# First attention layer: residual update moved from the Vector engine to accumulating DMAs on the Pool queue, with a second ELU buffer and the Pool scatter loop interleaved

A Trainium2 kernel in raw Bass, reviewed for correctness before it was run.

## The reference

~~~python
import numpy as np
import jax
import jax.numpy as jnp
def _softmax(x, axis=-1):
    return jax.nn.softmax(x, axis=axis)
def _gelu(x):
    return jax.nn.gelu(x, approximate=True)
def _silu(x):
    return jax.nn.silu(x)
def _sigmoid(x):
    return jax.nn.sigmoid(x)
def _layernorm(x, axis=-1, eps=1e-05):
    m = jnp.mean(x, axis=axis, keepdims=True)
    v = jnp.var(x, axis=axis, keepdims=True)
    return (x - m) / jnp.sqrt(v + eps)
def _scatter_add(tgt, idx, src, axis=0):
    return tgt.at[idx].add(src)
def _segment_sum(src, seg, n):
    return jax.ops.segment_sum(src, seg, n)
kernel_name = 'mk_adj_ffn_d2_adj_r2_6a599c'
def setup_inputs(seed: int=0):
    np.random.seed(seed)
    _w = jnp.asarray
    def _rec_inputs():
        import jax
        import jax.numpy as jnp
        _gk = jax.random.key(seed)
        x = -0.0005207 + 1.001 * jax.random.normal(jax.random.fold_in(_gk, 1), (128, 128, 128), jnp.float32)
        _w = (1.0 + jnp.arange(128, dtype=jnp.float32)) ** (-0.5)
        _w = _w / _w.mean()
        _pij = jnp.clip(0.0625 * _w[:, None] * _w[None, :], 0.0, 1.0)
        _a = jax.random.uniform(jax.random.fold_in(_gk, 2), (128, 128, 128)) < _pij
        adj = _a.astype(jnp.int32)
        return (x, adj)
    x, adj = _rec_inputs()
    def _L0_gnn_setup():
        import jax, jax.numpy as jnp
        import numpy as np
        B, N, F_IN, F_OUT = (1, 4096, 128, 128)
        ALPHA = 0.2
        NEG_INF = -9000000000000000.0
        key = jax.random.key(seed)
        ks = jax.random.split(key, 8)
        feat = jax.random.normal(ks[0], (B, N, F_IN), dtype=jnp.float32)
        adj = jax.random.randint(ks[1], (B, N, N), 0, 2, dtype=jnp.int32)
        s = 1.414 * (6.0 / (F_IN + F_OUT)) ** 0.5
        W = jax.random.uniform(ks[2], (F_IN, F_OUT), minval=-s, maxval=s, dtype=jnp.float32)
        a_1 = jax.random.normal(ks[3], (F_OUT, 1), dtype=jnp.float32) * 0.1
        a_2 = jax.random.normal(ks[4], (F_OUT, 1), dtype=jnp.float32) * 0.1
        a_12 = jax.random.normal(ks[5], (F_OUT, F_OUT), dtype=jnp.float32) * (1.0 / F_OUT ** 0.5)
        W_1 = jax.random.uniform(ks[6], (F_IN, F_OUT), minval=-s, maxval=s, dtype=jnp.float32)
        W_2 = jax.random.uniform(ks[7], (F_IN, F_OUT), minval=-s, maxval=s, dtype=jnp.float32)
        return {'feat': feat, 'adj': adj, 'W': W, 'a_1': a_1, 'a_2': a_2, 'a_12': a_12, 'W_1': W_1, 'W_2': W_2}
    _L0_gnn_all = _L0_gnn_setup()
    _L0_gnn_in = {k: v for k, v in _L0_gnn_all.items() if k in ('W', 'a_1', 'a_2', 'a_12', 'W_1', 'W_2')}
    del _L0_gnn_all
    def _L0_ffn_setup():
        import math
        import jax, jax.numpy as jnp
        import numpy as np
        CAPACITY_FACTOR = 1.25
        key = jax.random.key(seed)
        ks = jax.random.split(key, 5)
        B, L, D, F, E = (8, 4096, 128, 512, 8)
        h = jax.random.normal(ks[0], (B, L, D), dtype=jnp.float32)
        gate_w = jax.random.normal(ks[1], (D, E), dtype=jnp.float32) * 0.02
        gate_b = jnp.zeros((E,), dtype=jnp.float32)
        w1 = jax.random.normal(ks[2], (E, D, F), dtype=jnp.float32) * (1.0 / math.sqrt(D))
        b1 = jnp.zeros((E, F), dtype=jnp.float32)
        w2 = jax.random.normal(ks[3], (E, F, D), dtype=jnp.float32) * (1.0 / math.sqrt(F))
        b2 = jnp.zeros((E, D), dtype=jnp.float32)
        return {'h': h, 'gate_w': gate_w, 'gate_b': gate_b, 'w1': w1, 'b1': b1, 'w2': w2, 'b2': b2}
    _L0_ffn_all = _L0_ffn_setup()
    _L0_ffn_in = {k: v for k, v in _L0_ffn_all.items() if k in ('gate_w', 'gate_b', 'w1', 'b1', 'w2', 'b2')}
    del _L0_ffn_all
    def _L1_gnn_setup():
        import jax, jax.numpy as jnp
        import numpy as np
        NEG_INF = -1000000000000.0
        ALPHA = 0.2
        key = jax.random.key(seed)
        k1, k2, k3, k4, k5 = jax.random.split(key, 5)
        B, N, Cin, Cout = (8, 1024, 128, 128)
        x = jax.random.normal(k1, (B, N, Cin), dtype=jnp.float32)
        mask = jax.random.randint(k2, (B, N, N), 0, 2, dtype=jnp.int32)
        W = jax.random.normal(k3, (Cout, Cin), dtype=jnp.float32) * Cin ** (-0.5)
        a = jax.random.normal(k4, (2, Cout), dtype=jnp.float32) * Cout ** (-0.5)
        bias = jax.random.normal(k5, (Cout,), dtype=jnp.float32)
        return {'x': x, 'mask': mask, 'W': W, 'a': a, 'bias': bias}
    _L1_gnn_all = _L1_gnn_setup()
    _L1_gnn_in = {k: v for k, v in _L1_gnn_all.items() if k in ('W', 'a', 'bias')}
    del _L1_gnn_all
    def _L1_ffn_setup():
        import jax, jax.numpy as jnp
        import numpy as np
        B, N, D = (16, 2048, 128)
        NUM_EXPERTS, TOP_K, HEADS = (4, 2, 4)
        N_EDGES = 524288
        LN_EPS = 1e-05
        def _layernorm(x, g, b):
            mu = x.mean(-1, keepdims=True)
            var = ((x - mu) ** 2).mean(-1, keepdims=True)
            return (x - mu) * jax.lax.rsqrt(var + LN_EPS) * g + b
        def _forward(x, edge_index, W_gat, att_src, att_dst, b_gat, ln_gamma, ln_beta, W1, b1, W2, b2):
            Bc, Nc, Dc = x.shape
            M = Bc * Nc
            x_flat = x.reshape(M, Dc)
            h = (x_flat @ W_gat).reshape(M, HEADS, NUM_EXPERTS)
            loops = jnp.arange(M, dtype=edge_index.dtype)
            src = jnp.concatenate([edge_index[0], loops])
            dst = jnp.concatenate([edge_index[1], loops])
            a_src = (h * att_src).sum(-1)
            a_dst = (h * att_dst).sum(-1)
            e = jax.nn.leaky_relu(a_src[src] + a_dst[dst], negative_slope=0.2)
            e_max = jax.ops.segment_max(e, dst, num_segments=M)
            ee = jnp.exp(e - e_max[dst])
            denom = jax.ops.segment_sum(ee, dst, num_segments=M)
            alpha = ee / (denom[dst] + 1e-16)
            msg = h[src] * alpha[:, :, None]
            agg = jax.ops.segment_sum(msg, dst, num_segments=M).reshape(M, HEADS * NUM_EXPERTS) + b_gat
            scores = _layernorm(agg, ln_gamma, ln_beta).reshape(M, HEADS, NUM_EXPERTS).mean(1)
            scores = scores.reshape(Bc, Nc, NUM_EXPERTS)
            topk_s, topk_i = jax.lax.top_k(scores, TOP_K)
            w = jax.nn.softmax(topk_s, axis=-1)
            out = jnp.zeros_like(x)
            for ei in range(NUM_EXPERTS):
                g = jnp.where(topk_i == ei, w, 0.0).sum(-1)
                hh = jax.nn.gelu(x @ W1[ei] + b1[ei], approximate=False)
                out = out + g[..., None] * (hh @ W2[ei] + b2[ei])
            return out
        key = jax.random.key(seed)
        ks = jax.random.split(key, 8)
        s = 0.05
        return {'x': jax.random.normal(ks[0], (B, N, D), jnp.float32), 'W_gat': jax.random.normal(ks[1], (D, HEADS * NUM_EXPERTS), jnp.float32) * s, 'att_src': jax.random.normal(ks[2], (HEADS, NUM_EXPERTS), jnp.float32) * s, 'att_dst': jax.random.normal(ks[3], (HEADS, NUM_EXPERTS), jnp.float32) * s, 'b_gat': jnp.zeros((HEADS * NUM_EXPERTS,), jnp.float32), 'ln_gamma': jnp.ones((HEADS * NUM_EXPERTS,), jnp.float32), 'ln_beta': jnp.zeros((HEADS * NUM_EXPERTS,), jnp.float32), 'W1': jax.random.normal(ks[4], (NUM_EXPERTS, D, 2 * D), jnp.float32) * s, 'b1': jnp.zeros((NUM_EXPERTS, 2 * D), jnp.float32), 'W2': jax.random.normal(ks[5], (NUM_EXPERTS, 2 * D, D), jnp.float32) * s, 'b2': jnp.zeros((NUM_EXPERTS, D), jnp.float32), 'edge_index': jax.random.randint(ks[6], (2, N_EDGES), 0, B * N, jnp.int32)}
    _L1_ffn_all = _L1_ffn_setup()
    _L1_ffn_in = {k: v for k, v in _L1_ffn_all.items() if k in ('W_gat', 'att_src', 'att_dst', 'b_gat', 'ln_gamma', 'ln_beta', 'W1', 'b1', 'W2', 'b2', 'edge_index')}
    del _L1_ffn_all
    return {'x': x, 'adj': adj, 'L0_gnn_W': _L0_gnn_in['W'], 'L0_gnn_a_1': _L0_gnn_in['a_1'], 'L0_gnn_a_2': _L0_gnn_in['a_2'], 'L0_gnn_a_12': _L0_gnn_in['a_12'], 'L0_gnn_W_1': _L0_gnn_in['W_1'], 'L0_gnn_W_2': _L0_gnn_in['W_2'], 'L0_ffn_gate_w': _L0_ffn_in['gate_w'], 'L0_ffn_gate_b': _L0_ffn_in['gate_b'], 'L0_ffn_w1': _L0_ffn_in['w1'], 'L0_ffn_b1': _L0_ffn_in['b1'], 'L0_ffn_w2': _L0_ffn_in['w2'], 'L0_ffn_b2': _L0_ffn_in['b2'], 'L1_gnn_W': _L1_gnn_in['W'], 'L1_gnn_a': _L1_gnn_in['a'], 'L1_gnn_bias': _L1_gnn_in['bias'], 'L1_ffn_W_gat': _L1_ffn_in['W_gat'], 'L1_ffn_att_src': _L1_ffn_in['att_src'], 'L1_ffn_att_dst': _L1_ffn_in['att_dst'], 'L1_ffn_b_gat': _L1_ffn_in['b_gat'], 'L1_ffn_ln_gamma': _L1_ffn_in['ln_gamma'], 'L1_ffn_ln_beta': _L1_ffn_in['ln_beta'], 'L1_ffn_W1': _L1_ffn_in['W1'], 'L1_ffn_b1': _L1_ffn_in['b1'], 'L1_ffn_W2': _L1_ffn_in['W2'], 'L1_ffn_b2': _L1_ffn_in['b2'], 'L1_ffn_edge_index': _L1_ffn_in['edge_index']}
def reference(x, adj, L0_gnn_W, L0_gnn_a_1, L0_gnn_a_2, L0_gnn_a_12, L0_gnn_W_1, L0_gnn_W_2, L0_ffn_gate_w, L0_ffn_gate_b, L0_ffn_w1, L0_ffn_b1, L0_ffn_w2, L0_ffn_b2, L1_gnn_W, L1_gnn_a, L1_gnn_bias, L1_ffn_W_gat, L1_ffn_att_src, L1_ffn_att_dst, L1_ffn_b_gat, L1_ffn_ln_gamma, L1_ffn_ln_beta, L1_ffn_W1, L1_ffn_b1, L1_ffn_W2, L1_ffn_b2, L1_ffn_edge_index):
    import jax
    import jax.numpy as jnp
    def _L0_gnn_ref(feat, adj, W, a_1, a_2, a_12, W_1, W_2):
        import jax, jax.numpy as jnp
        import numpy as np
        B, N, F_IN, F_OUT = (1, 4096, 128, 128)
        ALPHA = 0.2
        NEG_INF = -9000000000000000.0
        h = jnp.matmul(feat, W)
        Ax = jnp.matmul(h, a_1)
        Ay = jnp.matmul(h, a_2)
        A_xy = jnp.matmul(jnp.matmul(h, a_12), jnp.swapaxes(h, 1, 2))
        logits = jnp.swapaxes(Ax, 1, 2) + Ay + A_xy
        e = jax.nn.leaky_relu(logits, negative_slope=ALPHA)
        e = jnp.where(adj > 0, e, NEG_INF)
        attention = jax.nn.softmax(e, axis=-1)
        h_prime = jnp.matmul(attention, feat)
        h_out = jnp.matmul(feat, W_1) + jnp.matmul(h_prime, W_2)
        return jax.nn.elu(h_out)
    def _L0_ffn_ref(h, gate_w, gate_b, w1, b1, w2, b2):
        import math
        import jax, jax.numpy as jnp
        import numpy as np
        CAPACITY_FACTOR = 1.25
        B, L, D = h.shape
        E = gate_w.shape[1]
        T = B * L
        C = max(1, math.ceil(CAPACITY_FACTOR * T / E))
        x = h.reshape(T, D)
        logits = x @ gate_w + gate_b
        probs = jax.nn.softmax(logits, axis=-1)
        idx = jnp.argmax(probs, axis=-1)
        prb = jnp.take_along_axis(probs, idx[:, None], axis=1)[:, 0]
        one_hot = jax.nn.one_hot(idx, E, dtype=jnp.float32)
        pos = (jnp.cumsum(one_hot, axis=0) * one_hot).sum(-1).astype(jnp.int32) - 1
        kept = pos < C
        pos_safe = jnp.where(kept, pos, C)
        buf = jnp.zeros((E, C, D), dtype=h.dtype).at[idx, pos_safe].set(x, mode='drop')
        hmid = jax.nn.relu(jnp.einsum('ecd,edf->ecf', buf, w1) + b1[:, None, :])
        ybuf = jnp.einsum('ecf,efd->ecd', hmid, w2) + b2[:, None, :]
        pos_g = jnp.minimum(pos, C - 1)
        y_tok = ybuf[idx, pos_g] * (prb * kept)[:, None]
        y = y_tok.reshape(B, L, D)
        y = jnp.nan_to_num(y, nan=0.0, posinf=10000.0, neginf=-10000.0)
        return y
    def _L1_gnn_ref(x, mask, W, a, bias):
        import jax, jax.numpy as jnp
        import numpy as np
        NEG_INF = -1000000000000.0
        ALPHA = 0.2
        hidden = jnp.einsum('bni,oi->bno', x, W)
        av = jnp.einsum('bno,ko->bnk', hidden, a)
        attn1, attn2 = (av[..., 0], av[..., 1])
        attn = attn1[:, :, None] + attn2[:, None, :]
        attn = jax.nn.leaky_relu(attn, negative_slope=ALPHA)
        attn = jnp.where(mask > 0, attn, attn + NEG_INF)
        attn = jax.nn.softmax(attn, axis=-1)
        out = jnp.einsum('bnm,bmo->bno', attn, hidden) + bias
        return out
    def _L1_ffn_ref(x, W_gat, att_src, att_dst, b_gat, ln_gamma, ln_beta, W1, b1, W2, b2, edge_index):
        import jax, jax.numpy as jnp
        import numpy as np
        B, N, D = (16, 2048, 128)
        NUM_EXPERTS, TOP_K, HEADS = (4, 2, 4)
        N_EDGES = 524288
        LN_EPS = 1e-05
        def _layernorm(x, g, b):
            mu = x.mean(-1, keepdims=True)
            var = ((x - mu) ** 2).mean(-1, keepdims=True)
            return (x - mu) * jax.lax.rsqrt(var + LN_EPS) * g + b
        def _forward(x, edge_index, W_gat, att_src, att_dst, b_gat, ln_gamma, ln_beta, W1, b1, W2, b2):
            Bc, Nc, Dc = x.shape
            M = Bc * Nc
            x_flat = x.reshape(M, Dc)
            h = (x_flat @ W_gat).reshape(M, HEADS, NUM_EXPERTS)
            loops = jnp.arange(M, dtype=edge_index.dtype)
            src = jnp.concatenate([edge_index[0], loops])
            dst = jnp.concatenate([edge_index[1], loops])
            a_src = (h * att_src).sum(-1)
            a_dst = (h * att_dst).sum(-1)
            e = jax.nn.leaky_relu(a_src[src] + a_dst[dst], negative_slope=0.2)
            e_max = jax.ops.segment_max(e, dst, num_segments=M)
            ee = jnp.exp(e - e_max[dst])
            denom = jax.ops.segment_sum(ee, dst, num_segments=M)
            alpha = ee / (denom[dst] + 1e-16)
            msg = h[src] * alpha[:, :, None]
            agg = jax.ops.segment_sum(msg, dst, num_segments=M).reshape(M, HEADS * NUM_EXPERTS) + b_gat
            scores = _layernorm(agg, ln_gamma, ln_beta).reshape(M, HEADS, NUM_EXPERTS).mean(1)
            scores = scores.reshape(Bc, Nc, NUM_EXPERTS)
            topk_s, topk_i = jax.lax.top_k(scores, TOP_K)
            w = jax.nn.softmax(topk_s, axis=-1)
            out = jnp.zeros_like(x)
            for ei in range(NUM_EXPERTS):
                g = jnp.where(topk_i == ei, w, 0.0).sum(-1)
                hh = jax.nn.gelu(x @ W1[ei] + b1[ei], approximate=False)
                out = out + g[..., None] * (hh @ W2[ei] + b2[ei])
            return out
        return _forward(x, edge_index, W_gat, att_src, att_dst, b_gat, ln_gamma, ln_beta, W1, b1, W2, b2)
    x = x + _L0_gnn_ref(_layernorm(x, axis=-1), adj, L0_gnn_W, L0_gnn_a_1, L0_gnn_a_2, L0_gnn_a_12, L0_gnn_W_1, L0_gnn_W_2)
    x = x + _L0_ffn_ref(_layernorm(x, axis=-1), L0_ffn_gate_w, L0_ffn_gate_b, L0_ffn_w1, L0_ffn_b1, L0_ffn_w2, L0_ffn_b2)
    x = x + _L1_gnn_ref(_layernorm(x, axis=-1), adj, L1_gnn_W, L1_gnn_a, L1_gnn_bias)
    x = x + _L1_ffn_ref(_layernorm(x, axis=-1), L1_ffn_W_gat, L1_ffn_att_src, L1_ffn_att_dst, L1_ffn_b_gat, L1_ffn_ln_gamma, L1_ffn_ln_beta, L1_ffn_W1, L1_ffn_b1, L1_ffn_W2, L1_ffn_b2, L1_ffn_edge_index)
    return x
_drawn_inputs = setup_inputs
def setup_inputs(seed=0):
    import zlib
    import numpy as np
    out = dict(_drawn_inputs(seed))
    spreads = {'L0_ffn_gate_b': (0.0, 0.1),
     'L0_ffn_b1': (0.0, 0.8),
     'L0_ffn_b2': (0.0, 0.8),
     'L1_ffn_b_gat': (0.0, 0.1),
     'L1_ffn_ln_gamma': (1.0, 0.6),
     'L1_ffn_ln_beta': (0.0, 0.1),
     'L1_ffn_b1': (0.0, 0.478),
     'L1_ffn_b2': (0.0, 0.1)}
    factors = {'L0_gnn_a_2': 6.842, 'L1_ffn_att_src': 8.0, 'L1_ffn_att_dst': 8.0}
    for name, (base, spread) in spreads.items():
        noise = np.random.default_rng([zlib.crc32(name.encode()), seed]).standard_normal(out[name].shape)
        drawn = base * np.exp(spread * noise) if base else spread * noise
        out[name] = jnp.asarray(drawn.astype(out[name].dtype))
    for name, factor in factors.items():
        out[name] = (out[name] * factor).astype(out[name].dtype)
    return out
~~~

## The kernel before

This version passed the check below.

Parts that the change does not touch are left out, as marked.

~~~python
import math
from contextlib import ExitStack
import concourse.bass as bass
from concourse import mybir
ALU = mybir.AluOpType
ACT = mybir.ActivationFunctionType
F32 = mybir.dt.float32
BF16 = mybir.dt.bfloat16
I32 = mybir.dt.int32
U32 = mybir.dt.uint32
AX_X = mybir.AxisListType.X
P = 128
GRAPHS = NODES = FEAT = 128
PER = 4
GROUPS = GRAPHS // PER
WIDE = PER * FEAT
EPS = 1e-5
SLOPE = 0.2
TOKENS = GRAPHS * NODES
EXPERTS = 8
HIDDEN = 512
HC = HIDDEN // P
CAPACITY = (5 * TOKENS + 4 * EXPERTS - 1) // (4 * EXPERTS)
SLOT_GROUPS = CAPACITY // WIDE
EDGES = 524288
COLS = EDGES // P
LOG_COLS = COLS.bit_length() - 1
LOG_EDGES = EDGES.bit_length() - 1
NODE_BIT = TOKENS
LOG_NODES = TOKENS.bit_length() - 1
KEY_INSIDE = 1 << 28
KEY_CLAMPED = 2 << 28
KEY_DROPPED = 4 << 28
FAN = 64
SEARCHES = 2 * NODES
HEADS = 4
TOP_EXPERTS = 4
GAT = HEADS * TOP_EXPERTS
ROW = GAT + HEADS
TAB = ROW + HEADS
WINDOW = 40
PART_TILES = 16
PART = PART_TILES * P
BLOCK = 2 * PART
BLOCKS_MAX = EDGES // BLOCK + 1
UNIT = 4
UNITS = GRAPHS // UNIT
MATES = 2
PAIRS = UNIT // MATES
ALL_PAIRS = GRAPHS // MATES
TURNS = 2 * P
ADJ_SLOTS = 4
X_PARTS = 4
CLEAR = 640
SLOT = FEAT + 2
NO_TOKEN = 2 * TOKENS
ARENA = 12416
HIDDEN1 = 256
HC1 = HIDDEN1 // P
BIG = 1e30
# ... lines 61 to 64 left out
def across(ap, n):
    return bass.AP(ap.tensor, 0, [[0, P], [1, n]])
def live(n, total=GROUPS):
    return not isinstance(n, int) or 0 <= n < total
def normalise(act, out, x, rstd, shift, g):
# ... lines 70 to 73 left out
    return last
def bn(dve, stats, x, g):
    for v in range(PER):
        q = g * PER + v
        last = dve.bn_stats(stats[:, bass.ds(q, 1), :].rearrange("p o s -> p (o s)"), x[:, bass.ds(q, 1), :].rearrange("p o f -> p (o f)"))
    return last
class Norm:
    def __init__(self, sem, tag, stats, scratch, rstd, shift, before=None):
        if before is None:
            self.made, self.rooted, self.done = (sem(f"norm_{n}_{tag}") for n in ("step", "root", "done"))
# ... lines 84 to 110 left out
class SumNorm:
    def __init__(self, sem, stats, mean, scratch, rstd, shift, squares, before=None):
        if before is None:
            self.made, self.rooted, self.done = (sem(f"norm_{n}_x0") for n in ("step", "root", "done"))
# ... lines 115 to 141 left out
class Attention:
    def __init__(self, sem, layer, x, masked, stats, rstd, shift, ident, w, view, small, banks, masked_s, key_made):
        def s(name):
            return sem(f"g{layer}_{name}")
        self.first = layer == 0
        self.x, self.masked, self.stats, self.rstd, self.shift, self.ident, self.w = x, masked, stats, rstd, shift, ident, w
        self.sides = 2 if self.first else 1
        self.feat, self.featT = view(0, 2, PER, FEAT), view(1024, 2, PER, NODES)
        self.deep = 3 if self.first else 4
        self.columns = self.sides * FEAT + 1
        self.right = view(2048, self.deep, PER, self.columns)
# ... lines 153 to 155 left out
        self.probs, self.probsT = view(7696, 2, PER, NODES), view(8720, PER, NODES)
        self.out, self.under, self.grown = view(9232, PER, FEAT), view(9744, PER, FEAT), view(10256, PER, FEAT)
        self.below, self.share = small[:, 0:2 * PER].rearrange("p (u v) -> p u v", u=2), small[:, 2 * PER:3 * PER]
        self.b_featT, self.b_queries, self.b_probsT, self.b_score = (
            banks[:, k, :].rearrange("p (v i) -> p v i", v=PER) for k in (0, 0, 4, 5))
        self.b_near = banks[:, 6:8, :].rearrange("p b (w i) -> p (b w) i", w=2)
        self.b_right = banks[:, 2:2 + self.sides, :].rearrange("p b i -> p (b i)").rearrange("p (v s i) -> p v s i", v=PER, s=self.sides)
        self.normed, self.turned, self.featT_s, self.asked, self.queries_s, self.righted, self.right_s = map(
            s, ("normed", "turned", "featT", "asked", "queries", "righted", "right"))
        self.scored, self.low_s, self.score_s, self.below_s, self.exped, self.probs_turned, self.probsT_s, self.out_s = map(
            s, ("scored", "low", "score", "below", "exped", "probs_turned", "probsT", "out"))
        self.shared, self.held, self.under_s, self.grown_s, self.elu, self.updated, self.stats_s = map(
            s, ("shared", "held", "under", "grown", "elu", "updated", "stats"))
        self.masked_s = masked_s
    def act_step(self, act, n, u):
            b, a, f = n + 2, n + 3, n + 4
            if live(n):
                act.wait_ge(self.probs_turned, n + 1)
                ge(act, self.out_s, n)
                act.activation(self.probsT[:, :, :], self.b_probsT[:, :, :], ACT.Copy).then_inc(self.probsT_s, 1)
            if live(b):
                act.wait_ge(self.scored, b + 1)
                ge(act, self.score_s, b)
                act.activation(self.low[:, :, :], self.b_score[:, :, :], ACT.Copy, scale=SLOPE).then_inc(self.low_s, 1)
            if live(a):
                act.wait_ge(self.turned, a + 1)
                ge(act, self.scored, a - 1)
# ... lines 183 to 186 left out
            if live(b):
                act.wait_ge(self.below_s, b + 1)
                ge(act, self.probs_turned, b - 1)
                for v in range(PER):
                    last = act.activation(self.probs[:, (u + 2) % 2, v, :], self.score[:, (u + 2) % 2, v, :], ACT.Exp,
                                          bias=self.below[:, (u + 2) % 2, v:v + 1])
                last.then_inc(self.exped, 1)
# ... lines 194 to 231 left out
    def act_step_first(self, act, n, u):
            m, b, a, f = n - 1, n + 2, n + 3, n + 4
            if live(b):
                act.wait_ge(self.scored, b + 1)
                ge(act, self.score_s, b)
                act.activation(self.low[:, :, :], self.b_score[:, :, :], ACT.Copy, scale=SLOPE).then_inc(self.low_s, 1)
            if live(a):
                act.wait_ge(self.turned, a + 1)
# ... lines 240 to 242 left out
                act.wait_ge(self.probs_turned, n + 1)
                ge(act, self.out_s, n)
                act.activation(self.probsT[:, :, :], self.b_probsT[:, :, :], ACT.Copy).then_inc(self.probsT_s, 1)
            if live(m):
                act.wait_ge(self.held, m + 1)
                act.activation(self.under[:, :, :], self.out[:, :, :], ACT.Relu, scale=-1.0).then_inc(self.under_s, 1)
            if live(b):
                act.wait_ge(self.righted, b + 1)
                ge(act, self.held, b - 2)
                act.activation(self.right[:, b % self.deep, :, 0:2 * FEAT], self.b_right.rearrange("p v s i -> p v (s i)"), ACT.Copy).then_inc(self.right_s, 1)
            if live(m):
                act.wait_ge(self.under_s, m + 1)
                ge(act, self.updated, m)
                act.activation(self.grown[:, :, :], self.under[:, :, :], ACT.Exp, scale=-1.0).then_inc(self.grown_s, 1)
            if live(a):
                act.wait_ge(self.asked, a + 1)
                ge(act, self.scored, a - 1)
                act.activation(self.queries[:, (u + 3) % 2, :, :], self.b_queries[:, :, :], ACT.Identity, bias=self.w["key_side"]).then_inc(self.queries_s, 1)
            if live(f):
                ge(act, self.turned, f - 1)
                normalise(act, self.feat[:, (u + 4) % 2, :, :], self.x, self.rstd, self.shift, f).then_inc(self.normed, 1)
            if live(b):
                act.wait_ge(self.below_s, b + 1)
                ge(act, self.probs_turned, b - 1)
                for v in range(PER):
                    last = act.activation(self.probs[:, (u + 2) % 2, v, :], self.score[:, (u + 2) % 2, v, :], ACT.Exp,
                                          bias=self.below[:, (u + 2) % 2, v:v + 1])
                last.then_inc(self.exped, 1)
    def pe_step_first(self, pe, n, u, first, middle):
            w = self.w
            b, a = n + 2, n + 3
# ... lines 274 to 290 left out
            if live(n):
                first()
                pe.wait_ge(self.exped, n + 1)
                ge(pe, self.probsT_s, n)
# ... lines 295 to 302 left out
                ge(pe, self.right_s, a)
                for v in range(PER):
                    last = pe.matmul(self.b_right[:, v, :, :], f[:, v, :], w["other"], start=True, stop=True)
                last.then_inc(self.righted, 1)
            if live(n):
                pe.wait_ge(self.probsT_s, n + 1)
                pe.wait_ge(self.right_s, n + 1)
                ge(pe, self.held, n)
                for v in range(PER):
                    last = pe.matmul(self.b_near[:, v, 0:FEAT + 1], self.probsT[:, v, :], self.right[:, n % self.deep, v, self.near], start=True, stop=True)
                last.then_inc(self.out_s, 1)
            middle()
    def dve_held(self, dve, m):
        if not live(m):
            return
        dve.wait_ge(self.out_s, m + 1)
        dve.reciprocal(self.share[:, :].unsqueeze(2), self.b_near[:, :, FEAT:FEAT + 1]).then_inc(self.shared, 1)
        dve.wait_ge(self.shared, m + 1)
        for v in range(PER):
            if self.first:
                last = dve.scalar_tensor_tensor(self.out[:, v, :], self.b_near[:, v, 0:FEAT], self.share[:, v:v + 1], self.right[:, m % self.deep, v, 0:FEAT],
                                                ALU.mult, ALU.add)
            else:
                q = self.x[:, m * PER + v, :]
                last = dve.scalar_tensor_tensor(q, self.b_near[:, v, 0:FEAT], self.share[:, v:v + 1], q, ALU.mult, ALU.add)
        last.then_inc(self.held if self.first else self.updated, 1)
    def dve_scores(self, dve, b):
        if not live(b):
            return
        dve.wait_ge(self.low_s, b + 1)
        ge(dve, self.exped, b - 1)
        dve.tensor_tensor(self.score[:, b % 2, :, :], self.b_score[:, :, :], self.low[:, :, :], ALU.max).then_inc(self.score_s, 1)
        dve.wait_ge(self.score_s, b + 1)
        dve.tensor_reduce(self.below[:, b % 2, :], self.score[:, b % 2, :, :], AX_X, ALU.max, negate=True).then_inc(self.below_s, 1)
    def dve_biased(self, dve, a):
        if not live(a):
            return
        dve.wait_ge(self.righted, a + 1)
        ge(dve, self.out_s, a - 3)
        dve.tensor_tensor(self.right[:, a % 4, :, 0:FEAT], self.b_right[:, :, 0, :],
                          self.w["bias"].unsqueeze(1).to_broadcast([P, PER, FEAT]), ALU.add).then_inc(self.right_s, 1)
    def dve_updated(self, dve, m):
        if not live(m):
            return
        mine = self.x[:, m * PER:(m + 1) * PER, :]
        if self.first:
            dve.wait_ge(self.grown_s, m + 1)
            dve.scalar_tensor_tensor(self.out[:, :, :], self.grown[:, :, :], -1.0, self.out[:, :, :], ALU.add, ALU.max).then_inc(self.elu, 1)
            dve.wait_ge(self.elu, m + 1)
            dve.tensor_tensor(mine, mine, self.out[:, :, :], ALU.add).then_inc(self.updated, 1)
        if self.first and m % 8 != 7:
            return
        dve.wait_ge(self.updated, m + 1)
        bn(dve, self.stats, self.x, m).then_inc(self.stats_s, 1)
class Gate:
    def __init__(self, sem, x, updated, chunk, ident, weight, featT, b_featT, b_out, into, stats, squared):
        self.stats, self.squared, self.squares = stats, squared, sem("gate_squares")
        self.turned, self.featT_s, self.projected, self.kept = (sem(f"gate_{n}") for n in ("turned", "featT", "projected", "kept"))
        self.x, self.updated, self.chunk, self.ident, self.weight, self.into = x, updated, chunk, ident, weight, into
        self.featT, self.b_featT, self.b_out = featT, b_featT, b_out
    def pe_turn(self, pe, g):
        pe.wait_ge(self.updated, g + 1)
        ge(pe, self.featT_s, g)
        for v in range(PER):
            last = pe.transpose(self.b_featT[:, v, :], self.x[:, g * PER + v, :], self.ident)
        last.then_inc(self.turned, 1)
    def act_copy(self, act, g):
        act.wait_ge(self.turned, g + 1)
        ge(act, self.projected, g)
        act.activation(self.featT[:, :, :], self.b_featT[:, :, :], ACT.Copy).then_inc(self.featT_s, 1)
    def pe_project(self, pe, g):
        pe.wait_ge(self.featT_s, g + 1)
        ge(pe, self.kept, g)
        for v in range(PER):
# ... lines 377 to 382 left out
    def act_square(self, act, g):
        act.wait_ge(self.kept, g + 1)
        ge(act, self.squares, g - g // self.chunk)
        for v in range(PER):
            q = g * PER + v
            last = act.activation(self.squared[:, v, :], self.x[:, q, :], ACT.Square, bias=self.into[:, g % self.chunk * PER + v, EXPERTS:EXPERTS + 1],
                                  accum_out=self.stats[:, q, 0:1])
        last.then_inc(self.squares, 1)
class Projection:
# ... lines 392 to 424 left out
def front(nc, sem, a, x, x_in, stats, scratch, rstd, shift, masked, tab, W, fills, ident, ones, upto, row_id, wanted, counted, found,
          keys_dram, slots_dram, rows_dram, edges_dram, ids_dram, table_dram, block, ping, ids, ids_in, known, free_semaphores):
    with ExitStack() as ctx:
        def sb(name, shape, dt=F32):
            return ctx.enter_context(nc.sbuf_tensor(name, shape, dt))
        pong = sb("sort_pong", [P, COLS])
        sense, bits = sb("sort_sense", [P, 14]), sb("sort_bits", [P, 8], I32)
        zeros = sb("zeros", [P, CLEAR])
        adjacent = sb("adjacent", [P, ADJ_SLOTS, WIDE], I32)
        arena = sb("arena", [P, ARENA])
        row_ids, counts, coarse = sb("row_ids", [P, SEARCHES], U32), sb("counts", [P, SEARCHES]), sb("coarse", [P, FAN])
# ... lines 436 to 442 left out
        banks = ctx.enter_context(nc.psum_tensor("banks", [P, 8, 512], F32))
# ... lines 444 to 447 left out
        edges_in, gate_in, gat_in, gat_made, key_made, shifted_ids, part_taken = (
            sem(n) for n in ("edges_in", "gate_in", "gat_in", "gat_made", "key_made", "shifted_ids", "part_taken"))
        zeroed, slots_clear, cleared, masked_s = (sem(n) for n in ("zeroed", "slots_clear", "cleared", "masked"))
        adj_in = [sem(f"adj_in{c}") for c in range(ADJ_SLOTS)]
        made, half_ready, turned, copied, sorted_s, keys_out, ids_s, ids_out = (
            sem(f"sort_{n}") for n in ("step", "half_ready", "turned", "copied", "sorted", "keys_out", "ids", "ids_out"))
        norms = [Norm(sem, "gnn0", stats, scratch, rstd, shift)]
        first_stats = sem("first_stats")
        att0 = Attention(sem, 0, x, masked, stats, rstd, shift, ident,
                         {"bilinear": W["bilinear"][:, :], "key_side": W["key_col"][:, :], "query_side": W["query_row0"][:, :],
                          "other": W["both0"][:, :], "fill": fills[:, 0, :]}, view, att_small, banks, masked_s, key_made)
        att1 = Attention(sem, 1, x, masked, stats, rstd, shift, ident,
                         {"key_side": W["key_row1"][:, :], "query_side": W["query_row1"][:, :],
                          "bias": W["bias1"][:, :], "other": W["other1"][:, :], "fill": fills[:, 1, :]},
                         view, att_small, banks, masked_s, key_made)
        GATED, LEVELS = 8, LOG_EDGES - LOG_COLS
        CHUNKS, ROWS = GROUPS // GATED, GATED * PER
        LEAD = 3
        PROJECTED = {LEAD + g + g // GATED: g for g in range(GROUPS)}
        LAST_OF = [LEAD + (c + 1) * GATED - 1 + c for c in range(CHUNKS)]
        spare = adjacent[:, :, :].rearrange("p c f -> p (c f)").bitcast(F32)
        spare_found = found[:, :, :].rearrange("p a n -> p (a n)")
        def of(flat, lo, *shape):
            names = "abcd"[:len(shape)]
            return flat[:, lo:lo + math.prod(shape)].rearrange(f"p ({' '.join(names)}) -> p {' '.join(names)}", **dict(zip(names, shape)))
        sent_feat = view(10792, 2, PER, SLOT)
        logits, resets = view(11832, ROWS, EXPERTS + 1), view(12120, EXPERTS, ROWS + 1)
        taken, order = of(spare_found, 0, EXPERTS, ROWS + 1), of(spare_found, 264, EXPERTS)
        best, prob, first_of, kept, base = (of(spare_found, 272 + k * ROWS, ROWS) for k in range(5))
        order_i = of(spare_found, 432, EXPERTS).bitcast(I32)
        grown, work = of(row_ids[:, :].bitcast(F32), 0, ROWS, EXPERTS), of(counts[:, :], 0, ROWS, EXPERTS)
        ahead = of(spare, 1536, EXPERTS, ROWS + 1)
        signs = of(spare, 0, LEVELS, P)
        b_place = banks[:, 1, 128:128 + ROWS * EXPERTS].rearrange("p (e n) -> p e n", e=EXPERTS)
        b_centre_gate, gate_summed, gate_centred = banks[:, 1, 384:384 + EXPERTS], sem("gate_summed"), sem("gate_centred")
        gate = Gate(sem, x, att0.updated, GATED, ident, gate_w[:, :], of(spare, 1024, PER, NODES),
                    banks[:, 4, :].rearrange("p (v i) -> p v i", v=PER), banks[:, 1, 0:PER * (EXPERTS + 1)].rearrange("p (v e) -> p v e", v=PER), logits,
                    stats, of(spare, 0, PER, FEAT))
        x0_norms = []
        for c in range(CHUNKS):
            cols = slice(c * ROWS, (c + 1) * ROWS)
            x0_norms.append(SumNorm(sem, stats[:, cols, :], logits[:, :, EXPERTS], scratch[:, :, cols], rstd[:, cols], shift[:, cols], gate.squares,
                                    x0_norms[-1] if c else None))
        route, less, exped, chosen_s, ranked, placed, ordered, routed = (sem(f"route_{n}") for n in (
            "step", "less", "exp", "chosen", "ranked", "placed", "order", "done"))
        LAG, CHUNK = 12, GROUPS // 4
# ... lines 494 to 502 left out
        ROOTED_AT, BEHIND_AT = {1: 1, 9: 2, 17: 3}, {1: 1, 9: 2, 17: 3}
        tabled = sem("tabled")
        sent_normed, sent = sem("sent_normed"), (sem("sent_even"), sem("sent_odd"))
        STEPS = EXPERTS * SLOT_GROUPS
        w1, w2 = view(0, 2, HIDDEN), view(1024, 2, HC, FEAT)
        RING = 5
# ... lines 509 to 520 left out
        BATCH, SEARCH, FETCHED = 8, 8, 7
# ... lines 522 to 545 left out
        HALF, BLOCKS = COLS // 2, COLS // P
        HALVED = 4
        TURNS_AFTER = {0: (0, 1, 2, 3), 9: (4,), 10: (5, 6, 7), 19: (8,), 20: (9, 10, 11), 29: (12,), 30: (13,), 31: (14,), 32: (15,), 41: (16,),
                       42: (17,), 43: (18,), 44: (19,), 53: (20,), 54: (21,), 56: (22,), 57: (23,), 66: (24,), 67: (25,), 69: (26,), 71: (27,)}
        from_to = {}
        REPEAT = 16
        key, spread_a, spread_b = (view(k * COLS, COLS).bitcast(I32) for k in range(3))
        KEY_PARTS = ((spread_a, 2 * MATES * NODES * (UNITS - 1) << LOG_NODES), (spread_b, 2 * NODES << 6),
                     (spread_a, NODE_BIT << 16), (spread_b, 3 * NODE_BIT << LOG_NODES))
        def clears(table):
            return -(-(math.prod(table.shape) // P) // (CLEAR * REPEAT))
        def clear(sp, table, done):
# ... lines 558 to 563 left out
        def _(dve):
# ... lines 565 to 654 left out
            for g in range(GROUPS):
                if g % (GROUPS // X_PARTS) == 0:
                    dve.wait_ge(x_in[g // (GROUPS // X_PARTS)], 16)
                bn(dve, stats, x, g).then_inc(first_stats, 1)
            dve.wait_ge(first_stats, GROUPS)
            norms[0].dve_before_root(dve)
            dve.wait_ge(edges_in, 32)
# ... lines 662 to 683 left out
            def choose(c):
                L = logits[:, :, 0:EXPERTS]
# ... lines 686 to 721 left out
            for n in range(-2, LAST_OF[-1] + 3):
                if n - 1 in PROJECTED:
# ... lines 724 to 728 left out
                    gate.dve_keep(dve, g)
                    dve.wait_ge(gate.kept, g + 1)
                att0.dve_held(dve, n - 1)
                att0.dve_scores(dve, n + 2)
                if n - 1 in LAST_OF:
                    x0_norms[LAST_OF.index(n - 1)].dve_behind_root(dve)
                    choose(LAST_OF.index(n - 1))
                if n - 2 in LAST_OF:
                    place(LAST_OF.index(n - 2))
                advance(2 if n > GATED and n % 2 == 0 and n <= GROUPS else 1)
                att0.dve_updated(dve, n - 1)
                if n in LAST_OF:
                    dve.wait_ge(att0.stats_s, LAST_OF.index(n) + 1)
                    x0_norms[LAST_OF.index(n)].dve_before_root(dve)
            def combine(n):
                dve.wait_ge(came[n % 2], 16 * (n // 2 + 1))
                mine = x[:, n * PER:(n + 1) * PER, :]
                dve.tensor_tensor(mine, mine, got[:, n % 2, :, :], ALU.add).then_inc(added, 1)
                dve.wait_ge(added, n + 1)
                bn(dve, stats, x, n).then_inc(got_stats, 1)
            for level in range(LEVELS):
                step(dve.tensor_scalar(signs[:, level, :], ident, sense[:, 7 + level:8 + level], None, ALU.mult))
            join()
            for _ in sorter:
                pass
# ... lines 754 to 806 left out
            for n in range(-3, GROUPS + 1):
# ... lines 808 to 820 left out
                if n >= CHUNK and n % CHUNK == 0:
                    dve.wait_ge(att1.stats_s, n)
                    gat_norms[n // CHUNK - 1].dve_before_root(dve)
                if n > CHUNK and n % CHUNK == 1:
# ... lines 825 to 847 left out
        def _(sp):
# ... lines 849 to 854 left out
            for c in range(GROUPS):
                ge(sp, masked_s, c - ADJ_SLOTS + 1)
                sp.dma_start(adjacent[:, c % ADJ_SLOTS, :], a["adj"][:, c * WIDE:(c + 1) * WIDE]).then_inc(adj_in[c % ADJ_SLOTS], 16)
            sp.wait_ge(zeroed, 1)
            clear(sp, slots_dram, slots_clear)
# ... lines 860 to 863 left out
            for s in sent:
                sp.wait_ge(s, 8 * PER * GROUPS)
            for n in range(STEPS):
                ge(sp, res_s, n - RING + 1)
# ... lines 868 to 881 left out
            for u in (0, 1):
                sp.dma_start(ids[:, u, :], ids_v[u]).then_inc(ids_in[u], 16)
            sp.wait_ge(cleared, clears(edges_dram) * 16 + 16)
            table_v = table_dram.rearrange("(b i) c -> i b c", i=NODES)
            for c in range(GROUPS // CHUNK):
                cols = slice(c * CHUNK * PER, (c + 1) * CHUNK * PER)
                sp.wait_ge(gat.kept, (c + 1) * CHUNK)
                sp.dma_start(table_v[:, cols, :], tab[:, cols, :]).then_inc(tabled, 16)
            sp.wait_ge(tabled, 16 * (GROUPS // CHUNK))
        @block.tensor
        def _(pe):
# ... lines 893 to 909 left out
            for n in range(-3, LAST_OF[-1] + 2):
                turned_now, projected_now = PROJECTED.get(n + 1), PROJECTED.get(n)
                def first():
                    before = [g for at, g in PROJECTED.items() if at <= n]
                    if before:
# ... lines 915 to 986 left out
        def _(act):
# ... lines 988 to 996 left out
            for c, (column, shift_by, bias) in enumerate(((pong, LOG_NODES, 0), (pong, 6, 0), (pong, 16, 0), (ping, LOG_NODES, NODE_BIT))):
# ... lines 998 to 1000 left out
                act.activation(KEY_PARTS[c][0], column[:, :].bitcast(I32), ACT.Copy, bias=float(bias << shift_by),
                               scale=float(1 << shift_by)).then_inc(shifted_ids, 1)
            act.wait_ge(norms[0].done, 1)
            act.wait_ge(part_taken, len(KEY_PARTS) + 1)
            def send_rows(g):
# ... lines 1006 to 1008 left out
                if g % GATED == 0:
                    act.wait_ge(routed, g // GATED + 1)
                act.activation(sent_feat[:, g % 2, :, FEAT:SLOT], mark[:, g * PER:(g + 1) * PER, :], ACT.Copy).then_inc(sent_normed, 1)
            for n in range(-4, LAST_OF[-1] + 3):
                if n in PROJECTED:
                    if PROJECTED[n] == 0:
                        act.wait_ge(masked_s, GROUPS)
                    gate.act_copy(act, PROJECTED[n])
                att0.act_step_first(act, n, n % 4)
# ... lines 1018 to 1021 left out
                for c in range(CHUNKS):
                    if n == LAST_OF[c] + 1:
                        act.wait_ge(less, c + 1)
                        act.activation(grown[:, :, :], work[:, :, :], ACT.Exp).then_inc(exped, 1)
                    if 2 < n - LAST_OF[c] <= 2 + GATED:
                        send_rows(c * GATED + n - LAST_OF[c] - 3)
            for g in range(GROUPS - GATED, GROUPS):
                send_rows(g)
            def copy_rows(m):
# ... lines 1031 to 1033 left out
                if m >= 4:
                    act.wait_ge(res_out[m % 2], 16 * PER * ((m - 4) // 2 + 1))
                act.activation(token_of[:, m % 4, :].unsqueeze(2), rows[m % RING][:, :, FEAT:FEAT + 1], ACT.Copy, bias=float(NO_TOKEN), scale=-1.0).then_inc(token_s, 1)
            def grow(n):
                e = n // SLOT_GROUPS
# ... lines 1039 to 1065 left out
            act.wait_ge(ranked_s, 1)
            for n in range(-4, GROUPS + LAG):
                att1.act_step(act, n, n % 4)
                if n in ROOTED_AT:
                    gnn1_norms[ROOTED_AT[n]].act_root(act)
                    act.wait_ge(gnn1_norms[ROOTED_AT[n]].done, ROOTED_AT[n] + 1)
                if n > CHUNK and n % CHUNK == 1 and n // CHUNK <= len(gat_norms):
                    gat_norms[n // CHUNK - 1].act_root(act)
                    act.wait_ge(gat_norms[n // CHUNK - 1].done, n // CHUNK)
                gat.act_step(act, n - LAG, n % 4)
        @block.gpsimd
        def _(pool):
            pool.memset(zeros[:, :], 0.0).then_inc(zeroed, 1)
            flat = masked[:, :, :].rearrange("p b j -> p (b j)")
            for c in range(GROUPS):
                pool.wait_ge(adj_in[c % ADJ_SLOTS], 16 * (c // ADJ_SLOTS + 1))
                pool.tensor_scalar(flat[:, c * WIDE:(c + 1) * WIDE], adjacent[:, c % ADJ_SLOTS, :], 0, None, ALU.is_le).then_inc(masked_s, 1)
            pool.iota(order_i[:, :], [[-1, EXPERTS]], base=EXPERTS, channel_multiplier=0).then_inc(ordered, 1)
            pool.iota(mark_i[:, :], [[-NODES, GRAPHS]], base=NO_TOKEN, channel_multiplier=-1).then_inc(ordered, 1)
            pool.memset(taken[:, :, :], 0.0).then_inc(ordered, 1)
            pool.wait_ge(part_taken, len(KEY_PARTS))
            pool.memset(resets[:, :, 1:ROWS + 1], 1.0).then_inc(ordered, 1)
            pool.memset(resets[:, :, 0:1], 0.0).then_inc(ordered, 1)
            pool.sem_inc(ordered, 1)
            def load(e):
                h = e % 2
                for to, of in ((w1[:, h, :], a["w1"]), (w2[:, h, :, :], a["w2"]), (b1[:, h, :], a["b1T"])):
                    pool.dma_start(to, of[e]).then_inc(w_in[h], 16)
                pool.dma_start(b2[:, h, :], bass.AP(a["b2"].tensor, e * FEAT, [[0, 1], [1, FEAT]])).then_inc(w_in[h], 16)
            pool.wait_ge(slots_clear, clears(slots_dram) * 16)
            for n in range(GROUPS):
                if n == GROUPS - GATED:
                    pool.wait_ge(att0.out_s, GROUPS)
                    load(0)
                    load(1)
                pool.wait_ge(sent_normed, n + 1)
                for v in range(PER):
                    q = n * PER + v
                    pool.indirect_dma_start(slots_dram, bass.IndirectOffsetOnAxis(send[:, q:q + 1], 0), sent_feat[:, n % 2, v, :], None,
                                            bounds_check=EXPERTS * CAPACITY - 1, oob_is_err=False).then_inc(sent[n % 2], 16)
            pool.wait_ge(unwritten, clears(rows_dram) * 16)
            for n in range(STEPS):
                pool.wait_ge(res_s, n + 1)
                pool.wait_ge(token_s, n + 1)
                for r in range(PER):
                    pool.indirect_dma_start(rows_dram, bass.IndirectOffsetOnAxis(token_of[:, n % 4, r:r + 1], 0), res[:, n % 2, r, :], None,
                                            bounds_check=TOKENS - 1, oob_is_err=False).then_inc(res_out[n % 2], 16)
                if (n + 1) % SLOT_GROUPS == 0 and n // SLOT_GROUPS + 2 < EXPERTS:
                    load(n // SLOT_GROUPS + 2)
            pool.wait_ge(sorted_s, 1)
            pool.iota(rank_views()[3], [[1, 3 * P]], base=0, channel_multiplier=0).then_inc(span_s, 1)
            pool.wait_ge(keys_out, 16)
            free_semaphores(early)
            pool.wait_ge(ranked_s, 1)
            for n in range(SEARCHES // SEARCH):
                ge(pool, looked, n - FETCHED + 1)
                for c in range(SEARCH):
                    q = n * SEARCH + c
                    pool.indirect_dma_start(fetched[n % FETCHED][:, c, :], None, keys_dram,
                                            bass.IndirectOffsetOnAxis(row_ids[:, q:q + 1], 0)).then_inc(fetched_s[n % FETCHED], 16)
        return tabled, 16 * (GROUPS // CHUNK)
def edges_and_experts1(nc, sem, a, x, rstd, shift, node, found, counted, source_ids, row_id, table_dram, edges_dram, out, ident, ones, block, ping, ids, rows, ids_in, rows_in, known, tabled, tables):
    E = TOP_EXPERTS
    SPAN = UNIT * NODES
    ROOT_GUESS = float(0x5F3759DF)
    with ExitStack() as ctx:
        def sb(name, shape, dt=F32):
            return ctx.enter_context(nc.sbuf_tensor(name, shape, dt))
        def ps(name, shape):
            return ctx.enter_context(nc.psum_tensor(name, shape, F32))
# ... lines 1136 to 1189 left out
        def _(dve):
# ... lines 1191 to 1256 left out
            S, C = self_w[:, :, :], clamp_w[:, :, :]
# ... lines 1258 to 1286 left out
            FULL, HALF_FULL = [P, UNIT, WINDOW, HEADS], [P, PAIRS, WINDOW, HEADS]
# ... lines 1288 to 1291 left out
            A, B = agg[:, :, :], square[:, :, :]
# ... lines 1293 to 1298 left out
            def turn(came, unit, theirs, after):
# ... lines 1300 to 1334 left out
                settle()
                dve.tensor_scalar(top[:, mine, :], newtop[:, :, :], 1.0, None, ALU.mult).then_inc(scored, 1)
                take(dve, exped, 2)
                for m in range(MATES):
# ... lines 1339 to 1373 left out
                FACES = [P, UNIT, E, E]
# ... lines 1375 to 1378 left out
                settle()
                dve.tensor_tensor(w_taken[:, :, :], s4[:, :, :], per4(first[:, :]), ALU.subtract).then_inc(gap_s, 1)
                then(dve.tensor_tensor(equals[:, :, :, :], equals[:, :, :, :], earlier[:, :, :].unsqueeze(1).to_broadcast(FACES), ALU.mult))
                then(dve.tensor_tensor(ahead[:, :, :, :], ahead[:, :, :, :], equals[:, :, :, :], ALU.add))
# ... lines 1383 to 1484 left out
        def _(act):
# ... lines 1486 to 1491 left out
            act.wait_ge(prepared, marks["first_terms"])
            act.activation(self_w[:, :, :], self_w[:, :, :], ACT.Exp).then_inc(init_exp, 1)
            act.activation(clamp_w[:, :, :], clamp_w[:, :, :], ACT.Exp).then_inc(init_exp, 1)
            def send(unit):
                take(act, summed, 1)
                act.dma_start(out[:, bass.ds(unit * UNIT, UNIT), :], y[:, :, :]).then_inc(out_done, 16)
            def turn(mine, before):
                for v in range(UNIT):
                    b = mine * UNIT + v
# ... lines 1501 to 1511 left out
                take(act, scored, 1)
                act.activation(sc[:, :, :, :], sc[:, :, :, :], ACT.Exp).then_inc(exped, 1)
                act.activation(fade[:, :, :], fade[:, :, :], ACT.Exp).then_inc(exped, 1)
                take(act, gap_s, 1)
                act.activation(w_taken[:, :, :], w_taken[:, :, :], ACT.Exp, scale=1.0 / HEADS).then_inc(gap_exped, 1)
            act.wait_ge(planned, 1)
            more, rest, late = bounds(act)
# ... lines 1519 to 1567 left out
def build(nc, a, out):
    keys_dram = nc.dram_tensor("keys", (EDGES // FAN, FAN), F32).ap()
    slots_dram = nc.dram_tensor("slots", (EXPERTS * CAPACITY, SLOT), F32).ap()
    rows_dram = nc.dram_tensor("token_results", (TOKENS, FEAT), F32).ap()
    table_dram = nc.dram_tensor("node_table", (TOKENS, TAB), F32).ap()
    ids_dram = nc.dram_tensor("edge_sources", (P + 4 * PART // COLS, COLS), U32).ap()
    edges_dram = nc.dram_tensor("edge_table", (BLOCKS_MAX * BLOCK, ROW), F32).ap()
    with ExitStack() as top:
        def sem(name):
            return nc.alloc_semaphore(name)
        def keep(name, shape, dt=F32):
            return top.enter_context(nc.sbuf_tensor(name, shape, dt))
# ... lines 1580 to 1592 left out
        W = {n: keep(n, [P, k]) for n, k in (("bilinear", P), ("key_col", 1), ("query_row0", P), ("both0", 2 * P),
                                             ("query_row1", P), ("key_row1", P), ("other1", P), ("bias1", P))}
        with ExitStack() as ctx:
            def sb(name, shape, dt=F32):
                return ctx.enter_context(nc.sbuf_tensor(name, shape, dt))
# ... lines 1598 to 1600 left out
            ps = ctx.enter_context(nc.psum_tensor("setup_ps", [P, 2, 512], F32))
# ... lines 1602 to 1635 left out
            def _(dve):
                dve.wait_ge(drawn, 7)
                for c in range(2 * MATES):
                    ids = wanted[:, c * ALL_PAIRS:(c + 1) * ALL_PAIRS].bitcast(I32)
                    dve.tensor_scalar(ids, ids, LOG_NODES, KEY_CLAMPED if c % 2 else KEY_INSIDE, ALU.logical_shift_left, ALU.bitwise_or).then_inc(keyed, 1)
                dve.wait_ge(keyed, 2 * MATES)
                dve.wait_ge(prod, 3)
# ... lines 1643 to 1667 left out
_OUTS = [((GRAPHS, NODES, FEAT), "float32")]
def kernel(**inputs):
# ... lines 1670 to 1706 left out
    for name, a in laid.items():
        a = _np.ascontiguousarray(a)
        arrays[f"in_{name}_dram"] = a
        args[name] = nc.dram_tensor(f"in_{name}_dram", a.shape, _mybir.dt.from_np(a.dtype), kind="ExternalInput").ap()
    (shape, dtype), = _OUTS
    out = nc.dram_tensor("out_dram", (NODES, GRAPHS, FEAT), _mybir.dt.from_np(_np.dtype(dtype)), kind="ExternalOutput").ap()
# ... lines 1713 to 1716 left out
~~~

## The change

The residual add `x += elu(out)` of layer 0 leaves the Vector engine. VectorE now writes the ELU in place into a `grown` buffer, and the Pool queue issues a DMA with `accum_op=ALU.add` that adds the buffer into `x`. A second buffer, borrowed from adjacency slot 1 once the masks are built, lets ScalarE run one group ahead of the DMA from group 5 on. The Pool's slot scatters are interleaved with these updates, and the layer-norm statistics of each chunk's last group move to the trip where they are needed.

~~~diff
--- before.py
+++ after.py
@@ -166,8 +166,9 @@
             s, ("scored", "low", "score", "below", "exped", "probs_turned", "probsT", "out"))
         self.shared, self.held, self.under_s, self.grown_s, self.elu, self.updated, self.stats_s = map(
             s, ("shared", "held", "under", "grown", "elu", "updated", "stats"))
         self.masked_s = masked_s
+        self.growns = [self.grown, self.grown]
     def act_step(self, act, n, u):
             b, a, f = n + 2, n + 3, n + 4
             if live(n):
                 act.wait_ge(self.probs_turned, n + 1)
@@ -251,10 +252,10 @@
                 ge(act, self.held, b - 2)
                 act.activation(self.right[:, b % self.deep, :, 0:2 * FEAT], self.b_right.rearrange("p v s i -> p v (s i)"), ACT.Copy).then_inc(self.right_s, 1)
             if live(m):
                 act.wait_ge(self.under_s, m + 1)
-                ge(act, self.updated, m)
-                act.activation(self.grown[:, :, :], self.under[:, :, :], ACT.Exp, scale=-1.0).then_inc(self.grown_s, 1)
+                ge(act, self.updated, 16 * (m if m < 5 else m - 1))
+                act.activation(self.grown_of(m)[:, :, :], self.under[:, :, :], ACT.Exp, scale=-1.0).then_inc(self.grown_s, 1)
             if live(a):
                 act.wait_ge(self.asked, a + 1)
                 ge(act, self.scored, a - 1)
                 act.activation(self.queries[:, (u + 3) % 2, :, :], self.b_queries[:, :, :], ACT.Identity, bias=self.w["key_side"]).then_inc(self.queries_s, 1)
@@ -311,8 +312,15 @@
                 for v in range(PER):
                     last = pe.matmul(self.b_near[:, v, 0:FEAT + 1], self.probsT[:, v, :], self.right[:, n % self.deep, v, self.near], start=True, stop=True)
                 last.then_inc(self.out_s, 1)
             middle()
+    def grown_of(self, m):
+        return self.growns[m % 2 if m >= 4 else 0]
+    def pool_update(self, pool, m):
+        if not live(m):
+            return
+        pool.wait_ge(self.elu, m + 1)
+        pool.dma_start(self.x[:, m * PER:(m + 1) * PER, :], self.grown_of(m)[:, :, :], accum_op=ALU.add).then_inc(self.updated, 16)
     def dve_held(self, dve, m):
         if not live(m):
             return
         dve.wait_ge(self.out_s, m + 1)
@@ -343,15 +351,12 @@
                           self.w["bias"].unsqueeze(1).to_broadcast([P, PER, FEAT]), ALU.add).then_inc(self.right_s, 1)
     def dve_updated(self, dve, m):
         if not live(m):
             return
-        mine = self.x[:, m * PER:(m + 1) * PER, :]
         if self.first:
             dve.wait_ge(self.grown_s, m + 1)
-            dve.scalar_tensor_tensor(self.out[:, :, :], self.grown[:, :, :], -1.0, self.out[:, :, :], ALU.add, ALU.max).then_inc(self.elu, 1)
-            dve.wait_ge(self.elu, m + 1)
-            dve.tensor_tensor(mine, mine, self.out[:, :, :], ALU.add).then_inc(self.updated, 1)
-        if self.first and m % 8 != 7:
+            grown = self.grown_of(m)
+            dve.scalar_tensor_tensor(grown[:, :, :], grown[:, :, :], -1.0, self.out[:, :, :], ALU.add, ALU.max).then_inc(self.elu, 1)
             return
         dve.wait_ge(self.updated, m + 1)
         bn(dve, self.stats, self.x, m).then_inc(self.stats_s, 1)
 class Gate:
@@ -360,9 +365,9 @@
         self.turned, self.featT_s, self.projected, self.kept = (sem(f"gate_{n}") for n in ("turned", "featT", "projected", "kept"))
         self.x, self.updated, self.chunk, self.ident, self.weight, self.into = x, updated, chunk, ident, weight, into
         self.featT, self.b_featT, self.b_out = featT, b_featT, b_out
     def pe_turn(self, pe, g):
-        pe.wait_ge(self.updated, g + 1)
+        pe.wait_ge(self.updated, 16 * (g + 1))
         ge(pe, self.featT_s, g)
         for v in range(PER):
             last = pe.transpose(self.b_featT[:, v, :], self.x[:, g * PER + v, :], self.ident)
         last.then_inc(self.turned, 1)
@@ -459,8 +464,9 @@
         att1 = Attention(sem, 1, x, masked, stats, rstd, shift, ident,
                          {"key_side": W["key_row1"][:, :], "query_side": W["query_row1"][:, :],
                           "bias": W["bias1"][:, :], "other": W["other1"][:, :], "fill": fills[:, 1, :]},
                          view, att_small, banks, masked_s, key_made)
+        att0.growns[1] = adjacent[:, 1, :].bitcast(F32).rearrange("p (v i) -> p v i", v=PER)
         GATED, LEVELS = 8, LOG_EDGES - LOG_COLS
         CHUNKS, ROWS = GROUPS // GATED, GATED * PER
         LEAD = 3
         PROJECTED = {LEAD + g + g // GATED: g for g in range(GROUPS)}
@@ -737,8 +743,11 @@
                     place(LAST_OF.index(n - 2))
                 advance(2 if n > GATED and n % 2 == 0 and n <= GROUPS else 1)
                 att0.dve_updated(dve, n - 1)
                 if n in LAST_OF:
+                    last = (LAST_OF.index(n) + 1) * GATED - 1
+                    dve.wait_ge(att0.updated, 16 * (last + 1))
+                    bn(dve, stats, x, last).then_inc(att0.stats_s, 1)
                     dve.wait_ge(att0.stats_s, LAST_OF.index(n) + 1)
                     x0_norms[LAST_OF.index(n)].dve_before_root(dve)
             def combine(n):
                 dve.wait_ge(came[n % 2], 16 * (n // 2 + 1))
@@ -1091,10 +1100,11 @@
                 h = e % 2
                 for to, of in ((w1[:, h, :], a["w1"]), (w2[:, h, :, :], a["w2"]), (b1[:, h, :], a["b1T"])):
                     pool.dma_start(to, of[e]).then_inc(w_in[h], 16)
                 pool.dma_start(b2[:, h, :], bass.AP(a["b2"].tensor, e * FEAT, [[0, 1], [1, FEAT]])).then_inc(w_in[h], 16)
-            pool.wait_ge(slots_clear, clears(slots_dram) * 16)
-            for n in range(GROUPS):
+            def scatter(n):
+                if n == 0:
+                    pool.wait_ge(slots_clear, clears(slots_dram) * 16)
                 if n == GROUPS - GATED:
                     pool.wait_ge(att0.out_s, GROUPS)
                     load(0)
                     load(1)
@@ -1102,8 +1112,15 @@
                 for v in range(PER):
                     q = n * PER + v
                     pool.indirect_dma_start(slots_dram, bass.IndirectOffsetOnAxis(send[:, q:q + 1], 0), sent_feat[:, n % 2, v, :], None,
                                             bounds_check=EXPERTS * CAPACITY - 1, oob_is_err=False).then_inc(sent[n % 2], 16)
+            for n in range(LAST_OF[-1] + 3):
+                att0.pool_update(pool, n)
+                for c in range(CHUNKS):
+                    if 2 < n - LAST_OF[c] <= 2 + GATED:
+                        scatter(c * GATED + n - LAST_OF[c] - 3)
+            for g in range(GROUPS - GATED, GROUPS):
+                scatter(g)
             pool.wait_ge(unwritten, clears(rows_dram) * 16)
             for n in range(STEPS):
                 pool.wait_ge(res_s, n + 1)
                 pool.wait_ge(token_s, n + 1)
~~~

## The check

The check is the build for the chip, then a run in the instruction-level simulator with its race detector on. The run must end, and the outputs must be finite and agree with the reference within bounds. The ways it can end:

A. it passes
B. a data race: two accesses to the same memory (SBUF, PSUM or DRAM) that nothing orders, a PSUM bank conflict among them
C. a semaphore race: a wait that different increments can meet, or an increment or clear that is not ordered with a wait and can change what the wait sees
D. deadlock or hang: instructions wait on each other for ever, whether the build finds the cycle, the simulator stops, or the run times out
E. NaN or inf turns up in an output or on the way
F. wrong values: finite, but they differ from the reference by more than the check allows
G. a read of memory that was never written or still holds another tile's data, or an access out of bounds
H. the build refuses the kernel: no space, an operand or instruction that the hardware rules do not allow, or a check of the builder such as low-precision accumulation
I. the chip stops the program with an error

## The review, before the run

**ELU arithmetic.** The new form `max(grown - 1, out)` is written in place over `grown`, element for element. The fp32 add into `x` is the same sum as before. Safe.

**Issuing engine.** The Trainium skill's DMA page allows accumulate during DMA only on the GpSimd path, and `pool.dma_start(..., accum_op=ALU.add)` is there. Both sides are fp32, [128, 4, 128]. Safe, if the builder takes the argument.

**Second buffer.** `adjacent[:, 1, :]` is floats 512–1023 of `spare`.
- `squared` uses 0–511, `gate.featT` 1024–1535 and `ahead` 1536–1799, so none of them overlaps it.
- `signs` covers 0–895 and does overlap. It is written after the DVE loop, which by then has waited for `16 * 32` on `att0.updated`, the full total.
- The last mask read of the slot is c=29. ACT waits `masked_s, GROUPS` at n=3, and the slot is first written at m=5 (n=6). Safe.

**`out` buffer.** The ELU read of group m precedes `dve_held(m+1)` on the same engine, with the `shared` wait between. ACT's read precedes `grown_s`. Safe.

**Statistics.** `bn` of groups 7, 15, 23 and 31 moves to n = 10, 19, 28, 37. There is still one `stats_s` increment per chunk, and the waits match.

**Pool order and deadlock.**
- `LAST_OF` is [10, 19, 28, 37]. The loop scatters groups 0–7 at n=13–20, 8–15 at n=22–29 and 16–23 at n=31–38; the tail does 24–31. This is the order of `send_rows`.
- Update n needs ACT and DVE trip n+1. The scatter at n needs ACT trip n.
- ACT's Exp at trip n needs updates up to n-3 (up to n-2 while m < 5), which Pool can always reach. No cycle found.
- The masks and `part_taken` before the loop do not depend on `updated`.

**Semaphore `updated`: the place that deserves the least trust.** It used to be incremented by one in-order engine. Now each group's DMA adds 16 to the same semaphore.

For m < 5, ACT waits `16 * m` before Exp(m), so DMA m-1 has finished before DMA m can be issued. One is in flight and the count is unambiguous.

From m = 5 the wait is `16 * (m - 1)`:
- Exp(5) needs 64, which is DMAs 0–3. DMA 4 may still be running when `elu` reaches 6 and Pool issues DMA 5. Pool waits only on `elu`.
- Exp(6) reuses buffer 0, which DMA 4 reads, and waits for 80. That count should mean DMAs 0–4, but 64 plus the increments of DMA 5, or a mix of 4 and 5, also reaches it.
- `pe_turn(4)` also waits for `16 * (g + 1)` = 80 before reading `x` of group 4. DMA 5 needs only out(5), which PE issued in the previous trip, so the same ambiguity holds.
- DVE's wait for 128 at n=10 has it too, since DMA 8 can be outstanding with DMA 7.

Other paths that might order DMA m-1 before DMA m:
- ACT's `act_copy(g)` at trip n=3+g (g < 8) waits for `turned`, which gives `16 * (g + 1)` = `16 * (m - 1)`. That is the same bound, not a tighter one.
- DVE waits on `updated` only once per chunk.
- Pool never waits on it.

Sharing the Pool queue does not close it. The skill's DMA page says that two DMAs in flight on one semaphore can satisfy a wait meant for the first, and asks for one semaphore per in-flight slot. Other rings in this kernel keep to that: `sent` even/odd, `res_out[n % 2]`, `adj_in[c]`, `fetched_s[n % FETCHED]`. Here two slots share one semaphore.

In the simulated timing DMA 4 would very likely finish a whole trip before DMA 5 starts, so the values would probably be right. The race detector judges by order. The pass case requires it to treat Pool-queue DMAs as completing in order. If it reports the unordered accesses to `x` or `grown` first, the result is a data race instead.

Chances: A 23%, B 12%, C 54%, D 3%, E 1%, F 2%, G 1%, H 4%, I 0%.

Forecast: C

## The result

The version failed with a semaphore race.

~~~text
SemaphoreRace: Pool (I-12225) increments semaphore 161:g0_updated from 80 to 96 and is not ordered after PE (I-3853)'s wait for it >= 80, which can be met by Pool (I-12223) (incremented it to 80) and also by this update: on hardware the wait may pass after either.
~~~

## The repair

A later version passed the same check. Against the failing version:

~~~diff
--- before.py
+++ after.py
@@ -313,18 +313,19 @@
                     last = pe.matmul(self.b_near[:, v, 0:FEAT + 1], self.probsT[:, v, :], self.right[:, n % self.deep, v, self.near], start=True, stop=True)
                 last.then_inc(self.out_s, 1)
             middle()
     def grown_of(self, m):
         return self.growns[m % 2 if m >= 4 else 0]
     def pool_update(self, pool, m):
         if not live(m):
             return
         pool.wait_ge(self.elu, m + 1)
+        ge(pool, self.updated, 16 * m)
         pool.dma_start(self.x[:, m * PER:(m + 1) * PER, :], self.grown_of(m)[:, :, :], accum_op=ALU.add).then_inc(self.updated, 16)
     def dve_held(self, dve, m):
         if not live(m):
             return
         dve.wait_ge(self.out_s, m + 1)
         dve.reciprocal(self.share[:, :].unsqueeze(2), self.b_near[:, :, FEAT:FEAT + 1]).then_inc(self.shared, 1)
         dve.wait_ge(self.shared, m + 1)
         for v in range(PER):
             if self.first:
~~~

## Why

**The fault.** `pool_update` issues one accumulating DMA per group, and each adds 16 to the same semaphore: `pool.wait_ge(self.elu, m + 1)`, then `pool.dma_start(..., accum_op=ALU.add).then_inc(self.updated, 16)`. Pool waits for the ELU of group m and has no wait of its own on `updated`. No brake on the number of DMAs in flight that the printed code shows is tighter than ScalarE's wait before the Exp: `ge(act, self.updated, 16 * (m if m < 5 else m - 1))`.

**The arithmetic.**
- For m < 5, Exp(m) needs 16·m. DMA m follows Exp(m) through `grown_s` and `elu`, so it is issued only after DMAs 0 to m-1 are complete.
- Exp(5) needs only 16·4 = 64, which DMAs 0 to 3 supply. DMA 4 may still be running when `elu` reaches 6 and Pool issues DMA 5.
- DMA 4 is meant to take the count from 64 to 80, and DMA 5 from 80 to 96. No wait holds DMA 5 back until DMA 4 is complete.

`pe_turn` waits with `pe.wait_ge(self.updated, 16 * (g + 1))`, which is 80 for g = 4. That wait should mean that the residual of group 4 is in `x`. DMA 5 can also supply increments towards 80.

The message says this. The increment "from 80 to 96" is DMA 5, and the one that "incremented it to 80" is DMA 4. The wait can be met by either.

Before the change, `updated` was raised by 1 from VectorE instructions. ScalarE's wait for the full m kept one group ahead of the next, so there was no such overlap.

**Other waits open in the same way.** ScalarE's Exp(6) waits for 80 before it rewrites buffer 0, which DMA 4 reads. VectorE waits for 128 before `bn` of group 7. The tool names only the PE wait; that these two were open as well is read from the code.

**The repair.** One line, `ge(pool, self.updated, 16 * m)`, now stands before the DMA. Pool issues its DMAs in program order. When it waits for 16·m, only DMAs 0 to m-1 have been issued, and together they supply exactly 16·m. DMA m therefore starts only after all of them are complete.

From then on, 16·(g + 1) can be reached only when DMAs 0 to g have landed. A wait that passes later, at 96, still implies 80. This is a cure and not a silencing: it removes the overlap, and with it the ambiguity in the PE, ScalarE and VectorE waits alike. The later version passed the whole check.

The two `grown` buffers keep some of their use, since ScalarE may still compute the next Exp while one DMA runs. What is lost is the overlap of one update DMA with the next.

**Lines without a part in it.** The in-place ELU, the buffer borrowed from `adjacent[:, 1, :]`, the moved `bn` and the interleaved `scatter` calls are not touched by the repair.

**Not settled.** No run shows whether the failing version's values were right, or what the tool would have reported next. The helper `ge` is in lines left out; it is taken to be a wait that is skipped at 0. Separate semaphores for even and odd groups, as in `sent`, would be another way; not run.

## On a chip

It could do harm. The Trainium skill's page "DMA: Bandwidth & Descriptors" says that a DMA's semaphore counts 16 engines that finish independently, and reports stale data on trn2 when two DMAs in flight share one semaphore; here PE could transpose `x` of group 4 before its residual has landed, or ScalarE could overwrite a `grown` buffer that DMA 4 still reads. Whether DMAs 4 and 5 would overlap in this kernel's real timing is not run.

## The review in hindsight

The review was right, down to the instruction. The deciding step was to ask what limits the DMAs in flight on `updated`, and to put numbers on each side of m = 5: "Exp(5) needs 64, which is DMAs 0–3. DMA 4 may still be running when `elu` reaches 6 and Pool issues DMA 5." It then named `pe_turn(4)` with its wait for 80, which is the wait in the message, and the paths it listed as possible orderings were rightly found not to close it.

One step was looser than it looked. "DMA 5 needs only out(5), which PE issued in the previous trip" passes over `act.wait_ge(self.probs_turned, n + 1)`, which stands before the Exp in the same trip of `act_step_first` and depends on PE's own trip n. Had `pe_turn(4)` come before that signal, DMA 5 would have been ordered behind PE's wait. The PE lines that would decide this are left out, and the message shows that no such order exists. The ScalarE wait for Exp(6) rested on the same step: a DMA 5 held behind PE's wait for 80 would have been held behind DMA 4 as well.

The 23% for a pass rested on the detector treating DMAs of one queue as completing in order, which the run refutes.

## What to carry to other kernels

When a result moves from a compute instruction to a DMA, count how many of those DMAs can be in flight on one semaphore at once. If nothing holds DMA k+1 back until DMA k is complete, a wait for 16·(k+1) can be filled in part by DMA k+1, and issuing both from one queue does not help. Look hardest where a wait is loosened to let an engine run ahead: here the trip at which `m` becomes `m - 1` is the first at which two can be in flight. Hold the issue until the earlier DMAs' full count has arrived, or give each in-flight slot its own semaphore and check that a slot's next DMA is issued only after its last one is complete, or wait only for the total of all the DMAs in flight, as this kernel does on `tabled`.
